# A change to a kernel

A Trainium2 kernel in Tile for eight cores. Each change is traced through the code before it is run; then its result is given, and at the end why.

## The inputs

From the reference program:

~~~python
kernel_name = 'mk_recurrent_d1_jaxref_r4_7b965c'
~~~

The reference program's inputs, by name, type and shape, before any split over the cores:

~~~text
L0_attn_x: bfloat16 [4, 1024, 256]
L0_attn_time_mix_k: bfloat16 [256]
L0_attn_time_mix_v: bfloat16 [256]
L0_attn_time_mix_r: bfloat16 [256]
L0_attn_time_decay: bfloat16 [256]
L0_attn_time_first: bfloat16 [256]
L0_attn_Wk: bfloat16 [256, 256]
L0_attn_Wv: bfloat16 [256, 256]
L0_attn_Wr: bfloat16 [256, 256]
L0_attn_Wo: bfloat16 [256, 256]
L0_attn_ln_w: bfloat16 [256]
L0_attn_ln_b: bfloat16 [256]
L0_ffn_router_weight: bfloat16 [8, 256]
L0_ffn_correction_bias: bfloat16 [8]
L0_ffn_w_gate: bfloat16 [8, 256, 128]
L0_ffn_w_up: bfloat16 [8, 256, 128]
L0_ffn_w_down: bfloat16 [8, 128, 256]
L0_ffn_sw_gate: bfloat16 [256, 128]
L0_ffn_sw_up: bfloat16 [256, 128]
L0_ffn_sw_down: bfloat16 [128, 256]
~~~

## The kernel

This version passes the check below.

~~~python
import contextlib
import concourse.bass as bass
from concourse import mybir
from concourse.libnrt import PhysicalAddress, get_dma_mask_from_physical, logical_to_physical_core_id
from concourse.masks import make_identity
F32 = mybir.dt.float32
BF = mybir.dt.bfloat16
ALU = mybir.AluOpType
AF = mybir.ActivationFunctionType
AX = mybir.AxisListType
ET = mybir.EngineType
EPS = 1e-5
def input_shard_spec():
    return {"L0_attn_x": (("core_a", "core_b"), "hbm", None)}
def route(arm, rank, engines):
    lg = arm.logical - arm.logical % 8 + rank
    pd = logical_to_physical_core_id(lg, arm.node_id_4, trn_type="TRN2")
    pa = PhysicalAddress.from_phys(pd, node_id=arm.node_id_4)
    free = get_dma_mask_from_physical(int(arm) % 128, pd)
    mine = [e for e in range(16) if free >> e & 1][:engines]
    assert len(mine) == engines
    return dict(pid=pa.pnc, routing_id=pa.rid, dma_engine_mask=sum(1 << e for e in mine))
def kernel(tc, ins, outs):
    nc = tc.nc
    with contextlib.ExitStack() as st:
        body(tc, nc, ins, outs[0], st)
def body(tc, nc, ins, out, st):
    V, S, P, T, Y = nc.vector, nc.scalar, nc.gpsimd, nc.tensor, nc.sync
    NE = 8
    x = ins["L0_attn_x"][:, :, :].flatten_outer_dims()
    cp = st.enter_context(tc.sbuf_pool(name="const", bufs=1))
    wk = st.enter_context(tc.sbuf_pool(name="work", bufs=4))
    pt = st.enter_context(tc.psum_pool(name="pt", bufs=2))
    pm = st.enter_context(tc.psum_pool(name="pm", bufs=4))
    pf = st.enter_context(tc.psum_pool(name="pf", bufs=2))
    dp = st.enter_context(tc.tile_pool(name="dram", bufs=1, space=bass.MemoryType.DRAM))
    st.enter_context(tc.manual_schedule(engines={ET.PE, ET.Activation, ET.DVE, ET.Pool, ET.SP}))
    def sb(shape, name, dt=F32):
        return cp.tile(shape, dt, name=name)
    stp = sb([128, 2], "stp")
    hal = sb([128, 2], "hal", BF)
    rec = sb([128, 8, 4, 256], "rec", BF)
    nh = sb([128, 2, 4], "nh")
    V.memset(nh[:], -0.5)
    P.memset(stp[:], 0.0)
    P.memset(hal[:], 0.0)
    cc = st.enter_context(tc.collective(replica_groups=[list(range(8))], shared_outs=[stp[:], hal[:], rec[:]], sems=6))
    wn = sb([128, 4, 2, 256], "wn", BF)
    vec = sb([128, 7, 2], "vec", BF)
    rwn = sb([8, 256], "rwn", BF)
    xt = sb([128, 4, 256], "xt", BF)
    cb = sb([128, 8], "cb", BF)
    sg, su = sb([128, 2, 128], "sg", BF), sb([128, 2, 128], "su", BF)
    wg, wu = sb([128, 8, 2, 128], "wg", BF), sb([128, 8, 2, 128], "wu", BF)
    sd, wd = sb([128, 256], "sd", BF), sb([128, 8, 256], "wd", BF)
    def ldw(i, nm):
        Y.dma_start(out=wn[:, i, :, :], in_=ins["L0_attn_" + nm][:, :].rearrange("(p k) c -> p k c", k=2))
    def ldv(i, nm):
        Y.dma_start(out=vec[:, i, :], in_=ins["L0_attn_" + nm][:].rearrange("(p k) -> p k", k=2))
    Y.dma_start(out=xt[:], in_=x.rearrange("(j p) c -> p j c", j=4))
    ldv(5, "time_decay")
    ldv(6, "time_first")
    Y.dma_start(out=rwn[:], in_=ins["L0_ffn_router_weight"][:, :])
    ldw(0, "Wk")
    ldv(0, "time_mix_k")
    ldv(1, "ln_w")
    ldv(2, "ln_b")
    Y.dma_start(out=cb[:], in_=ins["L0_ffn_correction_bias"][:].unsqueeze(0).broadcast_to([128, 8]))
    ldw(2, "Wr")
    ldv(3, "time_mix_r")
    ldw(1, "Wv")
    ldv(4, "time_mix_v")
    ldw(3, "Wo")
    junk = sb([128, 512], "junk", BF)
    V.memset(junk[:], 0.0)
    ident = sb([128, 128], "ident", BF)
    make_identity(nc, ident[:])
    ones = sb([128, 128], "ones", BF)
    P.memset(ones[:], 1.0)
    P.dma_start(out=sg[:], in_=ins["L0_ffn_sw_gate"][:, :].rearrange("(p k) i -> p k i", k=2))
    P.dma_start(out=su[:], in_=ins["L0_ffn_sw_up"][:, :].rearrange("(p k) i -> p k i", k=2))
    P.dma_start(out=wg[:], in_=ins["L0_ffn_w_gate"][:, :, :].rearrange("e (p k) i -> p e k i", k=2))
    P.dma_start(out=wu[:], in_=ins["L0_ffn_w_up"][:, :, :].rearrange("e (p k) i -> p e k i", k=2))
    P.dma_start(out=sd[:], in_=ins["L0_ffn_sw_down"][:, :])
    P.dma_start(out=wd[:], in_=ins["L0_ffn_w_down"][:, :, :].rearrange("e i h -> i e h"))
    dmy = sb([128, 1], "dmy")
    decay, first = sb([128, 2], "decay"), sb([128, 2], "first")
    S.activation(dmy[:], nh[:, 0, 0:1], AF.Exp)
    S.activation(decay[:], vec[:, 5, :], AF.Exp, scale=-1.0)
    S.activation(first[:], vec[:, 6, :], AF.Exp)
    S.activation(dmy[:], junk[:, 0:1], AF.Sqrt)
    warm = pm.tile([128, 512], F32, name="mm")
    def heat(n):
        for _ in range(n):
            T.matmul(warm[:], junk[:, 0:128], junk[:], start=True, stop=True)
    vf = sb([128, 7, 2], "vf")
    om = sb([128, 3, 2], "om")
    w1 = sb([128, 3, 2, 256], "w1", BF)
    w2 = sb([128, 3, 2, 256], "w2", BF)
    wo = sb([128, 2, 256], "wo", BF)
    def wT(i):
        ps = pt.tile([128, 2, 256], BF, name="tp")
        for k in range(2):
            for r in range(2):
                T.transpose(ps[:, k, r * 128:(r + 1) * 128], wn[:, i, r, k::2], ident[:])
        return ps
    vslot = {0: 0, 1: 4, 2: 3}
    def wev(i, ps, w, k, eng="S"):
        o, sc_ = (w1, vf[:, vslot[i], k:k + 1]) if w == 1 else (w2, om[:, i, k:k + 1])
        if eng == "S":
            S.activation(o[:, i, k, :], ps[:, k, :], AF.Identity, scale=sc_)
        else:
            V.tensor_scalar(o[:, i, k, :], ps[:, k, :], sc_, None, ALU.mult)
    def mixv(i):
        V.tensor_copy(vf[:, vslot[i], :], vec[:, vslot[i], :])
        V.tensor_scalar(om[:, i, :], vec[:, vslot[i], :], -1.0, 1.0, ALU.mult, ALU.add)
    heat(5)
    xps = pt.tile([128, 2, 512], BF, name="tp")
    for j in range(4):
        for k in range(2):
            T.transpose(xps[:, k, j * 128:(j + 1) * 128], xt[:, j, k::2], ident[:])
    rps = pf.tile([128, 2, 8], BF, name="ffn")
    for k in range(2):
        T.transpose(rps[:, k, :], rwn[:, k::2], ident[0:8, 0:8])
    kps = wT(0)
    heat(3)
    xT = sb([128, 2, 512], "xT", BF)
    S.copy(xT[:, :, 0:256], xps[:, :, 0:256])
    bst = sb([128, 4, 6], "bst")
    mv = sb([128, 4, 2], "mv")
    va = sb([128, 2, 4], "va")
    rs = sb([128, 2, 4], "rs")
    xn = sb([128, 4, 256], "xn", BF)
    xr = sb([128, 4, 256], "xr", BF)
    V.bn_stats(bst[:, 0, :], xt[:, 0, :])
    V.tensor_scalar(decay[:], decay[:], 1.0, None, ALU.add)
    V.bn_stats(bst[:, 1, :], xt[:, 1, :])
    V.bn_aggr(mv[:, 0, :], bst[:, 0, :])
    V.reciprocal(decay[:], decay[:])
    V.bn_stats(bst[:, 2, :], xt[:, 2, :])
    V.bn_aggr(mv[:, 1, :], bst[:, 1, :])
    V.bn_stats(bst[:, 3, :], xt[:, 3, :])
    V.bn_aggr(mv[:, 2, :], bst[:, 2, :])
    rwT = sb([128, 2, 8], "rwT", BF)
    V.tensor_copy(rwT[:], rps[:])
    V.bn_aggr(mv[:, 3, :], bst[:, 3, :])
    mixv(0)
    V.tensor_scalar(va[:, 0, :], mv[:, :, 1], EPS, None, ALU.add)
    V.tensor_scalar(va[:, 1, :], mv[:, :, 1], 1.0 + EPS, EPS * EPS, ALU.mult, ALU.add)
    S.activation(va[:], va[:], AF.Sqrt)
    S.activation(dmy[:], junk[:, 0:1], AF.Silu)
    V.tensor_copy(xT[:, :, 256:512], xps[:, :, 256:512])
    V.reciprocal(rs[:], va[:])
    rs1, rs2 = rs[:, 0, :], rs[:, 1, :]
    lg = pf.tile([128, 512], F32, name="ffn")
    for k in range(2):
        T.matmul(lg[:, 32:40], ones[:], rwT[:, k, :], start=(k == 0), stop=(k == 1))
    for j in range(4):
        for k in range(2):
            T.matmul(lg[:, j * 8:(j + 1) * 8], xT[:, k, j * 128:(j + 1) * 128], rwT[:, k, :], start=(k == 0), stop=(k == 1))
    rps_r = wT(2)
    rws, l1, sc, sfc = sb([128, 8], "rws"), sb([128, 4, 8], "l1"), sb([128, 4, 8], "sc"), sb([128, 4, 8], "sfc")
    l1r = sb([128, 4, 8], "l1r")
    bc_e = lambda ap: ap.unsqueeze(2).broadcast_to([128, 4, 8])
    bc_j = lambda ap: ap.unsqueeze(1).broadcast_to([128, 4, 8])
    def xr_(j):
        V.tensor_scalar(xr[:, j, :], xt[:, j, :], mv[:, j, 0:1], rs2[:, j:j + 1], ALU.subtract, ALU.mult)
    def xn_(j, eng=V):
        eng.tensor_scalar(xn[:, j, :], xt[:, j, :], mv[:, j, 0:1], rs1[:, j:j + 1], ALU.subtract, ALU.mult)
    xr_(0)
    V.tensor_copy(rws[:], lg[:, 32:40])
    xr_(1)
    V.tensor_tensor(l1[:], bc_j(rws[:]), bc_e(mv[:, 0:4, 0]), ALU.mult)
    xr_(2)
    V.tensor_tensor(l1[:], lg[:, 0:32].rearrange("p (j e) -> p j e", e=8), l1[:], ALU.subtract)
    xr_(3)
    V.scalar_tensor_tensor(l1[:], l1[:], 1e-20, bc_e(rs1[:, 0:4]), ALU.add, ALU.mult)
    S.activation(sc[:], l1[:], AF.Silu)
    xn_(3, P)
    wev(0, kps, 1, 0)
    wev(0, kps, 2, 0)
    wev(0, kps, 1, 1, "V")
    V.tensor_copy(vf[:, 1:3, :], vec[:, 1:3, :])
    V.reciprocal(l1r[:], l1[:])
    wev(0, kps, 2, 1, "V")
    aT = sb([128, 2, 512], "aT", BF)
    nT = sb([128, 2, 512], "nT", BF)
    arp = [pm.tile([128, 512], BF, name="mm") for k in range(2)]
    for j in range(4):
        for k in range(2):
            T.transpose(arp[k][:, j * 128:(j + 1) * 128], xr[:, j, k::2], ident[:])
    heat(3)
    S.activation(aT[:, 0, :], arp[0][:], AF.Identity, bias=vf[:, 2, 0:1], scale=vf[:, 1, 0:1])
    V.tensor_tensor(sc[:], sc[:], l1r[:], ALU.mult)
    V.tensor_scalar(aT[:, 1, :], arp[1][:], vf[:, 1, 1:2], vf[:, 2, 1:2], ALU.mult, ALU.add)
    hc = sb([128, 2], "hc", BF)
    S.copy(hc[:], aT[:, :, 511])
    for arm in tc.SwitchCoreId([ET.Pool], n=512):
        r = arm.logical % 8
        if r % 2 == 0:
            cc.remote_dma(hal[:], hc[:], remote_sem=cc.sems[0], **route(arm, r + 1, NE))
        else:
            cc.wait_inc(cc.sems[0], NE, acquire=[hal[:]])
    def kvr(i, ds):
        pss = [pm.tile([128, 512], F32, name="mm") for d in ds]
        for k in range(2):
            for d, ps in zip(ds, pss):
                dd = slice(d * 128, (d + 1) * 128)
                T.matmul(ps[:], w1[:, i, k, dd], aT[:, k, :], start=(k == 0), stop=False, skip_group_check=True)
                T.matmul(ps[:, 1:512], w2[:, i, k, dd], aT[:, k, 0:511], start=False, stop=False, skip_group_check=True)
        for d, ps in zip(ds, pss):
            for k in range(2):
                T.matmul(ps[:, 0:1], w2[:, i, k, d * 128:(d + 1) * 128], hal[:, k:k + 1], start=False, stop=(k == 1), skip_group_check=True)
        return pss
    vps = wT(1)
    K0, K1 = kvr(0, [0, 1])
    hi, sm = sb([128, 8, 2], "hi"), sb([128, 8, 2], "sm")
    gs, g2, gm = sb([128, 8], "gs"), sb([128, 8], "g2"), sb([128, 4, 2], "gm")
    mk, m8, mr = sb([128, 4, 8], "mk"), sb([128, 4, 8], "m8"), sb([128, 4, 8], "mr")
    e0, dn, comb = sb([128, 4, 8], "e0"), sb([128, 4], "dn"), sb([128, 4, 8], "comb", BF)
    V.tensor_tensor(sfc[:], sc[:], bc_j(cb[:]), ALU.add)
    xn_(0)
    s4 = sfc[:].rearrange("p j (g q t) -> p (j g) q t", g=2, q=2)
    V.tensor_tensor(hi[:], s4[:, :, :, 0], s4[:, :, :, 1], ALU.max)
    V.tensor_tensor(sm[:], s4[:, :, :, 0], s4[:, :, :, 1], ALU.add)
    xn_(1)
    V.tensor_tensor(gs[:], hi[:, :, 0], hi[:, :, 1], ALU.add)
    V.tensor_tensor(g2[:], sm[:, :, 0], sm[:, :, 1], ALU.max)
    xn_(2)
    V.tensor_tensor(gs[:], gs[:], g2[:], ALU.max)
    mixv(2)
    gsv = gs[:].rearrange("p (j g) -> p j g", g=2)
    V.tensor_tensor(gm[:, :, 0], gsv[:, :, 0], gsv[:, :, 1], ALU.is_ge)
    V.tensor_tensor(gm[:, :, 1], gsv[:, :, 0], gsv[:, :, 1], ALU.is_lt)
    wev(2, rps_r, 1, 0, "V")
    nps = pf.tile([128, 2, 512], BF, name="ffn")
    for j in range(4):
        for k in range(2):
            T.transpose(nps[:, k, j * 128:(j + 1) * 128], xn[:, j, k::2], ident[:])
    V.tensor_tensor(mk[:].rearrange("p j (g q) -> p (j g) q", g=2), sfc[:].rearrange("p j (g q) -> p (j g) q", g=2),
                    gm[:].rearrange("p j g -> p (j g)").unsqueeze(2).broadcast_to([128, 8, 4]), ALU.mult)
    wev(2, rps_r, 1, 1, "V")
    for j in range(4):
        V.max(m8[:, j, :], mk[:, j, :])
    wev(2, rps_r, 2, 0, "V")
    V.memset(m8[:, :, 2:8], 1e30)
    wev(2, rps_r, 2, 1, "V")
    for j in range(4):
        V.match_replace(out=mr[:, j, :], in_to_replace=m8[:, j, :], in_values=mk[:, j, :], imm_value=-1e30)
    mixv(1)
    V.scalar_tensor_tensor(e0[:], mr[:], -1e30, sc[:], ALU.is_equal, ALU.mult)
    wev(1, vps, 1, 0, "V")
    V.tensor_reduce(dn[:], e0[:], AX.X, ALU.add)
    V.tensor_copy(nT[:, 0, :], nps[:, 0, :])
    V.tensor_scalar(dn[:], dn[:], 1e-20, None, ALU.add)
    V.tensor_copy(nT[:, 1, :], nps[:, 1, :])
    V.reciprocal(dn[:], dn[:])
    wev(1, vps, 1, 1, "V")
    V.tensor_tensor(comb[:], e0[:], bc_e(dn[:]), ALU.mult)
    Kb, Kf = sb([128, 2, 512], "Kb", BF), sb([128, 2, 512], "Kf", BF)
    Sl = sb([128, 2, 512], "Sl")
    se = sb([128, 2], "se")
    S.activation(Kf[:, 0, :], K0[:], AF.Identity, scale=first[:, 0:1])
    S.activation(Kf[:, 1, :], K1[:], AF.Identity, scale=first[:, 1:2])
    def scan(o, d, init):
        V.tensor_tensor_scan(o, decay[:, d:d + 1].broadcast_to([128, 512]), Kf[:, d, :], init, ALU.mult, ALU.add)
    wev(1, vps, 2, 0, "V")
    scan(Sl[:, 0, :], 0, 0.0)
    cps = pf.tile([8, 512], BF, name="ffn")
    for j in range(4):
        T.transpose(cps[:, j * 128:(j + 1) * 128], comb[:, j, :], ident[:])
    cT = sb([8, 512], "cT", BF)
    S.copy(cT[:], cps[:])
    wev(1, vps, 2, 1)
    S.copy(Kb[:, 0, :], K0[:])
    S.copy(Kb[:, 1, :], K1[:])
    cd = dp.tile([4, 8, 128], BF, name="cd")
    Y.dma_start(out=cd[:].rearrange("j e t -> e j t"), in_=cT[:].rearrange("e (j t) -> e j t", j=4))
    cB = sb([128, 4, 8, 128], "cB", BF)
    for j in range(4):
        Y.dma_start(out=cB[:, j, :, :], in_=cd[j:j + 1, :, :].broadcast_to([128, 8, 128]))
    scan(Sl[:, 1, :], 1, 0.0)
    V.tensor_copy(se[:], Sl[:, :, 511])
    for arm in tc.SwitchCoreId([ET.Pool], n=512):
        r = arm.logical % 8
        if r % 2 == 0:
            cc.remote_dma(stp[:], se[:], remote_sem=cc.sems[1], **route(arm, r + 1, NE))
        else:
            cc.wait_inc(cc.sems[1], NE, acquire=[stp[:]])
    hhs = {}
    def gu(j, u):
        tsl = slice(j * 128, (j + 1) * 128)
        es = [8] if u == 2 else range(4 * u, 4 * u + 4)
        n = len(es)
        gp = pm.tile([128, 4, 128], F32, name="mm")
        up = pm.tile([128, 4, 128], F32, name="mm")
        for dst, w, ws in ((gp, wg, sg), (up, wu, su)):
            for q, e in enumerate(es):
                for k in range(2):
                    lw = ws[:, k, :] if e == 8 else w[:, e, k, :]
                    T.matmul(dst[:, q, :], lw, nT[:, k, tsl], start=(k == 0), stop=(k == 1))
        a = wk.tile([128, 4, 128], BF, name="a")
        S.activation(a[:, 0:n, :], gp[:, 0:n, :], AF.Silu)
        hh = wk.tile([128, 4, 128], BF, name="hh" if u < 2 else "hs")
        hhs[j, u] = hh
        return lambda: V.tensor_tensor(hh[:, 0:n, :], a[:, 0:n, :], up[:, 0:n, :], ALU.mult)
    def cmul(j, u, eng):
        hcb = wk.tile([128, 4, 128], BF, name="hcb")
        eng.tensor_tensor(hcb[:], hhs[j, u][:], cB[:, j, 4 * u:4 * u + 4, :], ALU.mult)
        hhs[j, u] = hcb
    ffns = {}
    def down(j):
        ffns[j] = pf.tile([128, 256], F32, name="ffn")
        for e in [8] + list(range(8)):
            hh = hhs[j, 2] if e == 8 else hhs[j, e // 4]
            T.matmul(ffns[j][:], hh[:, 0 if e == 8 else e % 4, :], sd[:] if e == 8 else wd[:, e, :], start=e == 8, stop=e == 7)
    Rb, RV = sb([128, 2, 512], "Rb", BF), sb([128, 2, 512], "RV", BF)
    S2, zz = sb([128, 2, 512], "S2", BF), sb([128, 2, 512], "zz", BF)
    def zfin(d):
        scan(S2[:, d, :], d, stp[:, d:d + 1])
        V.tensor_tensor(zz[:, d, :], S2[:, d, :], Kb[:, d, :], ALU.add)
        V.tensor_tensor(zz[:, d, :], zz[:, d, :], RV[:, d, :], ALU.mult)
    ss = {}
    def ymat(j):
        y = pt.tile([128, 256], F32, name="tp")
        for d in range(2):
            T.matmul(y[:], zz[:, d, j * 128:(j + 1) * 128], wo[:, d, :], start=(d == 0), stop=(d == 1))
        s = wk.tile([128, 256], BF, name="s")
        V.tensor_tensor(s[:], y[:], xn[:, j, :], ALU.add)
        ss[j] = s
    def fin(j):
        g = wk.tile([128, 256], BF, name="g")
        S.activation(g[:], ffns[j][:], AF.Silu)
        V.tensor_tensor(ss[j][:], ss[j][:], g[:], ALU.mult)
        V.tensor_tensor(rec[:, 0, j, :], ss[j][:], xt[:, j, :], ALU.add)
    def send(j):
        for arm in tc.SwitchCoreId([ET.Pool], n=512):
            r = arm.logical % 8
            if r:
                cc.remote_dma(rec[:, r, j, :], rec[:, 0, j, :], remote_sem=cc.sems[2 + j], **route(arm, 0, NE))
            else:
                cc.wait_inc(cc.sems[2 + j], 7 * NE, acquire=[rec[:, 1:8, j, :]])
    ov = out[:, :, :].flatten_outer_dims().rearrange("(r j p) c -> p r j c", r=8, j=4)
    def store(j):
        Y.dma_start(out=ov[:, :, j, :], in_=rec[:, :, j, :], cond=(pid_s == 0))
    pid_s = nc.sync.partition_id()
    R0, R1 = kvr(2, [0, 1])
    ops = pt.tile([128, 2, 256], BF, name="tp")
    for r in range(2):
        for k in range(2):
            T.transpose(ops[:, r, k * 128:(k + 1) * 128], wn[:, 3, k, r::2], ident[:])
    for d, ps in enumerate((R0, R1)):
        S.activation(Rb[:, d, :], ps[:], AF.Tanh, scale=0.5)
    S.mul(wo[:].rearrange("d r (p k) -> d r k p", k=2), ops[:].rearrange("d r (k p) -> d r k p", k=2), 0.5)
    gu(0, 0)()
    V0, V1 = kvr(1, [0, 1])
    for d, ps in enumerate((V0, V1)):
        V.scalar_tensor_tensor(RV[:, d, :], Rb[:, d, :], 1.0, ps[:], ALU.add, ALU.mult)
    gu(0, 1)()
    gu(0, 2)()
    zfin(0)
    gu(1, 0)()
    zfin(1)
    cmul(0, 0, P)
    cmul(0, 1, P)
    gu(1, 1)()
    gu(1, 2)()
    cmul(1, 0, P)
    cmul(1, 1, P)
    for j in range(4):
        down(j)
        ymat(j)
        if j + 2 < 4:
            for u in range(3):
                gu(j + 2, u)()
            cmul(j + 2, 0, P)
            cmul(j + 2, 1, P)
        fin(j)
        send(j)
        store(j)
~~~

## The check

Each version is built for the chip and then run in the instruction-level simulator with its race detector on. The run must end, and the outputs must be finite and agree with the reference within bounds. A version can fail by a data race, a semaphore race, a deadlock, NaN or inf, wrong values, a read of memory that it has not written, or a refusal by the build. The simulator fills memory that was never written with NaN and refuses most reads of bytes that still belong to an earlier tile. Tile gives a tile its slot at its first write; tiles of one tag take their slots in the order in which the code first writes them, while other ready work may be reordered; a deadlock over slots is found when the kernel is built. The race detector takes semaphore waits and drains, with what follows from them, as order. Queue order serves between TensorE's matmuls and transposes, except in the row-tile case below; on another engine it does not order a compute instruction's write after an earlier compute instruction's read, whatever the distance. It also counts as data races, when nothing orders them, two engines on one PSUM bank and 32-partition quadrant, reads included; two matmuls from different row tiles of one tiling mode into one bank and quadrant; and two Pool instructions in which different Q7 cores both read or both write the same 16 partitions, the cores being counted from each operand's start partition. A wait on an engine's compute instruction covers its earlier compute instructions. Most reads of SBUF or PSUM bytes last written under another tensor's name are refused, padding included.

## Change 1, to the kernel above

~~~diff
--- before.py
+++ after.py
@@ -29,7 +29,7 @@
     NE = 8
     x = ins["L0_attn_x"][:, :, :].flatten_outer_dims()
     cp = st.enter_context(tc.sbuf_pool(name="const", bufs=1))
-    wk = st.enter_context(tc.sbuf_pool(name="work", bufs=4))
+    wk = st.enter_context(tc.sbuf_pool(name="work", bufs=8))
     pt = st.enter_context(tc.psum_pool(name="pt", bufs=2))
     pm = st.enter_context(tc.psum_pool(name="pm", bufs=4))
     pf = st.enter_context(tc.psum_pool(name="pf", bufs=2))
@@ -40,36 +40,37 @@
     stp = sb([128, 2], "stp")
     hal = sb([128, 2], "hal", BF)
     rec = sb([128, 8, 4, 256], "rec", BF)
-    nh = sb([128, 2, 4], "nh")
-    V.memset(nh[:], -0.5)
     P.memset(stp[:], 0.0)
     P.memset(hal[:], 0.0)
     cc = st.enter_context(tc.collective(replica_groups=[list(range(8))], shared_outs=[stp[:], hal[:], rec[:]], sems=6))
-    wn = sb([128, 4, 2, 256], "wn", BF)
+    wn = [sb([128, 2, 256], f"wn{i}", BF) for i in range(4)]
     vec = sb([128, 7, 2], "vec", BF)
     rwn = sb([8, 256], "rwn", BF)
-    xt = sb([128, 4, 256], "xt", BF)
+    xt = [sb([128, 2, 256], f"xt{h}", BF) for h in range(2)]
+    xj = lambda j: xt[j // 2][:, j % 2, :]
     cb = sb([128, 8], "cb", BF)
     sg, su = sb([128, 2, 128], "sg", BF), sb([128, 2, 128], "su", BF)
     wg, wu = sb([128, 8, 2, 128], "wg", BF), sb([128, 8, 2, 128], "wu", BF)
     sd, wd = sb([128, 256], "sd", BF), sb([128, 8, 256], "wd", BF)
     def ldw(i, nm):
-        Y.dma_start(out=wn[:, i, :, :], in_=ins["L0_attn_" + nm][:, :].rearrange("(p k) c -> p k c", k=2))
+        Y.dma_start(out=wn[i][:], in_=ins["L0_attn_" + nm][:, :].rearrange("(p k) c -> p k c", k=2))
     def ldv(i, nm):
         Y.dma_start(out=vec[:, i, :], in_=ins["L0_attn_" + nm][:].rearrange("(p k) -> p k", k=2))
-    Y.dma_start(out=xt[:], in_=x.rearrange("(j p) c -> p j c", j=4))
-    ldv(5, "time_decay")
-    ldv(6, "time_first")
+    xv = x.rearrange("(h j p) c -> h p j c", h=2, j=2)
+    for h in range(2):
+        Y.dma_start(out=xt[h][:], in_=xv[h])
     Y.dma_start(out=rwn[:], in_=ins["L0_ffn_router_weight"][:, :])
     ldw(0, "Wk")
     ldv(0, "time_mix_k")
     ldv(1, "ln_w")
     ldv(2, "ln_b")
-    Y.dma_start(out=cb[:], in_=ins["L0_ffn_correction_bias"][:].unsqueeze(0).broadcast_to([128, 8]))
     ldw(2, "Wr")
     ldv(3, "time_mix_r")
     ldw(1, "Wv")
+    Y.dma_start(out=cb[:], in_=ins["L0_ffn_correction_bias"][:].unsqueeze(0).broadcast_to([128, 8]))
     ldv(4, "time_mix_v")
+    ldv(5, "time_decay")
+    ldv(6, "time_first")
     ldw(3, "Wo")
     junk = sb([128, 512], "junk", BF)
     V.memset(junk[:], 0.0)
@@ -77,216 +78,140 @@
     make_identity(nc, ident[:])
     ones = sb([128, 128], "ones", BF)
     P.memset(ones[:], 1.0)
+    P.dma_start(out=wg[:], in_=ins["L0_ffn_w_gate"][:, :, :].rearrange("e (p k) i -> p e k i", k=2))
+    P.dma_start(out=wu[:], in_=ins["L0_ffn_w_up"][:, :, :].rearrange("e (p k) i -> p e k i", k=2))
     P.dma_start(out=sg[:], in_=ins["L0_ffn_sw_gate"][:, :].rearrange("(p k) i -> p k i", k=2))
     P.dma_start(out=su[:], in_=ins["L0_ffn_sw_up"][:, :].rearrange("(p k) i -> p k i", k=2))
-    P.dma_start(out=wg[:], in_=ins["L0_ffn_w_gate"][:, :, :].rearrange("e (p k) i -> p e k i", k=2))
-    P.dma_start(out=wu[:], in_=ins["L0_ffn_w_up"][:, :, :].rearrange("e (p k) i -> p e k i", k=2))
     P.dma_start(out=sd[:], in_=ins["L0_ffn_sw_down"][:, :])
-    P.dma_start(out=wd[:], in_=ins["L0_ffn_w_down"][:, :, :].rearrange("e i h -> i e h"))
+    even = nc.vector.partition_id() % 2 == 0
     dmy = sb([128, 1], "dmy")
-    decay, first = sb([128, 2], "decay"), sb([128, 2], "first")
-    S.activation(dmy[:], nh[:, 0, 0:1], AF.Exp)
-    S.activation(decay[:], vec[:, 5, :], AF.Exp, scale=-1.0)
-    S.activation(first[:], vec[:, 6, :], AF.Exp)
     S.activation(dmy[:], junk[:, 0:1], AF.Sqrt)
     warm = pm.tile([128, 512], F32, name="mm")
     def heat(n):
         for _ in range(n):
             T.matmul(warm[:], junk[:, 0:128], junk[:], start=True, stop=True)
-    vf = sb([128, 7, 2], "vf")
-    om = sb([128, 3, 2], "om")
-    w1 = sb([128, 3, 2, 256], "w1", BF)
-    w2 = sb([128, 3, 2, 256], "w2", BF)
+    vf = sb([128, 2, 2], "vf")
+    mx = [sb([128, 2, 2], f"mx{i}") for i in range(3)]
+    ww = [sb([128, 2, 2, 256], f"ww{i}", BF) for i in range(3)]
     wo = sb([128, 2, 256], "wo", BF)
     def wT(i):
         ps = pt.tile([128, 2, 256], BF, name="tp")
         for k in range(2):
             for r in range(2):
-                T.transpose(ps[:, k, r * 128:(r + 1) * 128], wn[:, i, r, k::2], ident[:])
+                T.transpose(ps[:, k, r * 128:(r + 1) * 128], wn[i][:, r, k::2], ident[:])
         return ps
     vslot = {0: 0, 1: 4, 2: 3}
-    def wev(i, ps, w, k, eng="S"):
-        o, sc_ = (w1, vf[:, vslot[i], k:k + 1]) if w == 1 else (w2, om[:, i, k:k + 1])
+    def wev(i, ps, ks, eng):
+        for k in ks:
+            for w in range(2):
+                o, sc_ = ww[i][:, w, k, :], mx[i][:, w, k:k + 1]
+                if eng == "S":
+                    S.activation(o, ps[:, k, :], AF.Identity, scale=sc_)
+                else:
+                    V.tensor_scalar(o, ps[:, k, :], sc_, None, ALU.mult)
+    def mixv(i, eng):
         if eng == "S":
-            S.activation(o[:, i, k, :], ps[:, k, :], AF.Identity, scale=sc_)
+            S.copy(mx[i][:, 0, :], vec[:, vslot[i], :])
+            S.activation(mx[i][:, 1, :], vec[:, vslot[i], :], AF.Identity, scale=-1.0, bias=1.0)
         else:
-            V.tensor_scalar(o[:, i, k, :], ps[:, k, :], sc_, None, ALU.mult)
-    def mixv(i):
-        V.tensor_copy(vf[:, vslot[i], :], vec[:, vslot[i], :])
-        V.tensor_scalar(om[:, i, :], vec[:, vslot[i], :], -1.0, 1.0, ALU.mult, ALU.add)
-    heat(5)
-    xps = pt.tile([128, 2, 512], BF, name="tp")
-    for j in range(4):
-        for k in range(2):
-            T.transpose(xps[:, k, j * 128:(j + 1) * 128], xt[:, j, k::2], ident[:])
-    rps = pf.tile([128, 2, 8], BF, name="ffn")
-    for k in range(2):
-        T.transpose(rps[:, k, :], rwn[:, k::2], ident[0:8, 0:8])
-    kps = wT(0)
-    heat(3)
-    xT = sb([128, 2, 512], "xT", BF)
-    S.copy(xT[:, :, 0:256], xps[:, :, 0:256])
+            V.tensor_copy(mx[i][:, 0, :], vec[:, vslot[i], :])
+            V.tensor_scalar(mx[i][:, 1, :], vec[:, vslot[i], :], -1.0, 1.0, ALU.mult, ALU.add)
     bst = sb([128, 4, 6], "bst")
     mv = sb([128, 4, 2], "mv")
     va = sb([128, 2, 4], "va")
     rs = sb([128, 2, 4], "rs")
     xn = sb([128, 4, 256], "xn", BF)
     xr = sb([128, 4, 256], "xr", BF)
-    V.bn_stats(bst[:, 0, :], xt[:, 0, :])
-    V.tensor_scalar(decay[:], decay[:], 1.0, None, ALU.add)
-    V.bn_stats(bst[:, 1, :], xt[:, 1, :])
-    V.bn_aggr(mv[:, 0, :], bst[:, 0, :])
-    V.reciprocal(decay[:], decay[:])
-    V.bn_stats(bst[:, 2, :], xt[:, 2, :])
-    V.bn_aggr(mv[:, 1, :], bst[:, 1, :])
-    V.bn_stats(bst[:, 3, :], xt[:, 3, :])
-    V.bn_aggr(mv[:, 2, :], bst[:, 2, :])
+    xT = sb([128, 2, 512], "xT", BF)
     rwT = sb([128, 2, 8], "rwT", BF)
+    heat(5)
+    xps = pt.tile([128, 2, 512], BF, name="tp")
+    for h in range(2):
+        for j in (2 * h, 2 * h + 1):
+            for k in range(2):
+                T.transpose(xps[:, k, j * 128:(j + 1) * 128], xj(j)[:, k::2], ident[:])
+        S.copy(xT[:, :, h * 256:(h + 1) * 256], xps[:, :, h * 256:(h + 1) * 256])
+    rps = pf.tile([128, 2, 8], BF, name="ffn")
+    for k in range(2):
+        T.transpose(rps[:, k, :], rwn[:, k::2], ident[0:8, 0:8])
+    for j in range(4):
+        V.bn_stats(bst[:, j, :], xj(j))
+        if j:
+            V.bn_aggr(mv[:, j - 1, :], bst[:, j - 1, :])
     V.tensor_copy(rwT[:], rps[:])
     V.bn_aggr(mv[:, 3, :], bst[:, 3, :])
-    mixv(0)
     V.tensor_scalar(va[:, 0, :], mv[:, :, 1], EPS, None, ALU.add)
     V.tensor_scalar(va[:, 1, :], mv[:, :, 1], 1.0 + EPS, EPS * EPS, ALU.mult, ALU.add)
     S.activation(va[:], va[:], AF.Sqrt)
     S.activation(dmy[:], junk[:, 0:1], AF.Silu)
-    V.tensor_copy(xT[:, :, 256:512], xps[:, :, 256:512])
-    V.reciprocal(rs[:], va[:])
-    rs1, rs2 = rs[:, 0, :], rs[:, 1, :]
-    lg = pf.tile([128, 512], F32, name="ffn")
+    lg = pf.tile([128, 5, 8], F32, name="ffn")
     for k in range(2):
-        T.matmul(lg[:, 32:40], ones[:], rwT[:, k, :], start=(k == 0), stop=(k == 1))
+        T.matmul(lg[:, 4, :], ones[:], rwT[:, k, :], start=(k == 0), stop=(k == 1))
     for j in range(4):
         for k in range(2):
-            T.matmul(lg[:, j * 8:(j + 1) * 8], xT[:, k, j * 128:(j + 1) * 128], rwT[:, k, :], start=(k == 0), stop=(k == 1))
-    rps_r = wT(2)
+            T.matmul(lg[:, j, :], xT[:, k, j * 128:(j + 1) * 128], rwT[:, k, :], start=(k == 0), stop=(k == 1))
+    wps = wT(0)
     rws, l1, sc, sfc = sb([128, 8], "rws"), sb([128, 4, 8], "l1"), sb([128, 4, 8], "sc"), sb([128, 4, 8], "sfc")
     l1r = sb([128, 4, 8], "l1r")
     bc_e = lambda ap: ap.unsqueeze(2).broadcast_to([128, 4, 8])
     bc_j = lambda ap: ap.unsqueeze(1).broadcast_to([128, 4, 8])
     def xr_(j):
-        V.tensor_scalar(xr[:, j, :], xt[:, j, :], mv[:, j, 0:1], rs2[:, j:j + 1], ALU.subtract, ALU.mult)
-    def xn_(j, eng=V):
-        eng.tensor_scalar(xn[:, j, :], xt[:, j, :], mv[:, j, 0:1], rs1[:, j:j + 1], ALU.subtract, ALU.mult)
+        V.tensor_scalar(xr[:, j, :], xj(j), mv[:, j, 0:1], rs2[:, j:j + 1], ALU.subtract, ALU.mult)
+    def xn_(j):
+        V.tensor_scalar(xn[:, j, :], xj(j), mv[:, j, 0:1], rs1[:, j:j + 1], ALU.subtract, ALU.mult)
+    V.reciprocal(rs[:], va[:])
+    rs1, rs2 = rs[:, 0, :], rs[:, 1, :]
+    V.tensor_copy(rws[:], lg[:, 4, :])
     xr_(0)
-    V.tensor_copy(rws[:], lg[:, 32:40])
+    V.tensor_tensor(l1[:], bc_j(rws[:]), bc_e(mv[:, :, 0]), ALU.mult)
     xr_(1)
-    V.tensor_tensor(l1[:], bc_j(rws[:]), bc_e(mv[:, 0:4, 0]), ALU.mult)
+    V.tensor_tensor(l1[:], lg[:, 0:4, :], l1[:], ALU.subtract)
     xr_(2)
-    V.tensor_tensor(l1[:], lg[:, 0:32].rearrange("p (j e) -> p j e", e=8), l1[:], ALU.subtract)
+    V.scalar_tensor_tensor(l1[:], l1[:], 1e-20, bc_e(rs1), ALU.add, ALU.mult)
     xr_(3)
-    V.scalar_tensor_tensor(l1[:], l1[:], 1e-20, bc_e(rs1[:, 0:4]), ALU.add, ALU.mult)
+    mixv(0, "S")
+    wev(0, wps, [0], "S")
     S.activation(sc[:], l1[:], AF.Silu)
-    xn_(3, P)
-    wev(0, kps, 1, 0)
-    wev(0, kps, 2, 0)
-    wev(0, kps, 1, 1, "V")
-    V.tensor_copy(vf[:, 1:3, :], vec[:, 1:3, :])
-    V.reciprocal(l1r[:], l1[:])
-    wev(0, kps, 2, 1, "V")
+    wev(0, wps, [1], "S")
+    V.tensor_copy(vf[:], vec[:, 1:3, :])
+    xn_(0)
+    heat(2)
     aT = sb([128, 2, 512], "aT", BF)
     nT = sb([128, 2, 512], "nT", BF)
     arp = [pm.tile([128, 512], BF, name="mm") for k in range(2)]
     for j in range(4):
         for k in range(2):
             T.transpose(arp[k][:, j * 128:(j + 1) * 128], xr[:, j, k::2], ident[:])
-    heat(3)
-    S.activation(aT[:, 0, :], arp[0][:], AF.Identity, bias=vf[:, 2, 0:1], scale=vf[:, 1, 0:1])
-    V.tensor_tensor(sc[:], sc[:], l1r[:], ALU.mult)
-    V.tensor_scalar(aT[:, 1, :], arp[1][:], vf[:, 1, 1:2], vf[:, 2, 1:2], ALU.mult, ALU.add)
+    rps_r = wT(2)
+    for k in range(2):
+        V.tensor_scalar(aT[:, k, :], arp[k][:], vf[:, 0, k:k + 1], vf[:, 1, k:k + 1], ALU.mult, ALU.add)
     hc = sb([128, 2], "hc", BF)
-    S.copy(hc[:], aT[:, :, 511])
+    V.tensor_copy(hc[:], aT[:, :, 511])
+    V.reciprocal(l1r[:], l1[:])
     for arm in tc.SwitchCoreId([ET.Pool], n=512):
         r = arm.logical % 8
         if r % 2 == 0:
             cc.remote_dma(hal[:], hc[:], remote_sem=cc.sems[0], **route(arm, r + 1, NE))
         else:
             cc.wait_inc(cc.sems[0], NE, acquire=[hal[:]])
-    def kvr(i, ds):
-        pss = [pm.tile([128, 512], F32, name="mm") for d in ds]
-        for k in range(2):
-            for d, ps in zip(ds, pss):
+    P.dma_start(out=wd[:], in_=ins["L0_ffn_w_down"][:, :, :].rearrange("e i h -> i e h"))
+    mixv(2, "S")
+    wev(2, rps_r, [0, 1], "S")
+    decay, first = sb([128, 2], "decay"), sb([128, 2], "first")
+    tv, sl, sln = sb([128, 2, 2], "tv"), sb([128, 2, 2], "sl"), sb([128, 2, 2], "sln")
+    def kvr_main(i, pss, ks):
+        for k in ks:
+            for d, ps in enumerate(pss):
                 dd = slice(d * 128, (d + 1) * 128)
-                T.matmul(ps[:], w1[:, i, k, dd], aT[:, k, :], start=(k == 0), stop=False, skip_group_check=True)
-                T.matmul(ps[:, 1:512], w2[:, i, k, dd], aT[:, k, 0:511], start=False, stop=False, skip_group_check=True)
-        for d, ps in zip(ds, pss):
+                T.matmul(ps[:], ww[i][:, 0, k, dd], aT[:, k, :], start=(k == 0), stop=False, skip_group_check=True)
+                T.matmul(ps[:, 1:512], ww[i][:, 1, k, dd], aT[:, k, 0:511], start=False, stop=False, skip_group_check=True)
+    def kvr_halo(i, pss):
+        for d, ps in enumerate(pss):
             for k in range(2):
-                T.matmul(ps[:, 0:1], w2[:, i, k, d * 128:(d + 1) * 128], hal[:, k:k + 1], start=False, stop=(k == 1), skip_group_check=True)
-        return pss
+                T.matmul(ps[:, 0:1], ww[i][:, 1, k, d * 128:(d + 1) * 128], hal[:, k:k + 1], start=False, stop=(k == 1), skip_group_check=True)
+    Kp = [pm.tile([128, 512], F32, name="mm") for d in range(2)]
+    kvr_main(0, Kp, [0, 1])
     vps = wT(1)
-    K0, K1 = kvr(0, [0, 1])
-    hi, sm = sb([128, 8, 2], "hi"), sb([128, 8, 2], "sm")
-    gs, g2, gm = sb([128, 8], "gs"), sb([128, 8], "g2"), sb([128, 4, 2], "gm")
-    mk, m8, mr = sb([128, 4, 8], "mk"), sb([128, 4, 8], "m8"), sb([128, 4, 8], "mr")
-    e0, dn, comb = sb([128, 4, 8], "e0"), sb([128, 4], "dn"), sb([128, 4, 8], "comb", BF)
-    V.tensor_tensor(sfc[:], sc[:], bc_j(cb[:]), ALU.add)
-    xn_(0)
-    s4 = sfc[:].rearrange("p j (g q t) -> p (j g) q t", g=2, q=2)
-    V.tensor_tensor(hi[:], s4[:, :, :, 0], s4[:, :, :, 1], ALU.max)
-    V.tensor_tensor(sm[:], s4[:, :, :, 0], s4[:, :, :, 1], ALU.add)
-    xn_(1)
-    V.tensor_tensor(gs[:], hi[:, :, 0], hi[:, :, 1], ALU.add)
-    V.tensor_tensor(g2[:], sm[:, :, 0], sm[:, :, 1], ALU.max)
-    xn_(2)
-    V.tensor_tensor(gs[:], gs[:], g2[:], ALU.max)
-    mixv(2)
-    gsv = gs[:].rearrange("p (j g) -> p j g", g=2)
-    V.tensor_tensor(gm[:, :, 0], gsv[:, :, 0], gsv[:, :, 1], ALU.is_ge)
-    V.tensor_tensor(gm[:, :, 1], gsv[:, :, 0], gsv[:, :, 1], ALU.is_lt)
-    wev(2, rps_r, 1, 0, "V")
-    nps = pf.tile([128, 2, 512], BF, name="ffn")
-    for j in range(4):
-        for k in range(2):
-            T.transpose(nps[:, k, j * 128:(j + 1) * 128], xn[:, j, k::2], ident[:])
-    V.tensor_tensor(mk[:].rearrange("p j (g q) -> p (j g) q", g=2), sfc[:].rearrange("p j (g q) -> p (j g) q", g=2),
-                    gm[:].rearrange("p j g -> p (j g)").unsqueeze(2).broadcast_to([128, 8, 4]), ALU.mult)
-    wev(2, rps_r, 1, 1, "V")
-    for j in range(4):
-        V.max(m8[:, j, :], mk[:, j, :])
-    wev(2, rps_r, 2, 0, "V")
-    V.memset(m8[:, :, 2:8], 1e30)
-    wev(2, rps_r, 2, 1, "V")
-    for j in range(4):
-        V.match_replace(out=mr[:, j, :], in_to_replace=m8[:, j, :], in_values=mk[:, j, :], imm_value=-1e30)
-    mixv(1)
-    V.scalar_tensor_tensor(e0[:], mr[:], -1e30, sc[:], ALU.is_equal, ALU.mult)
-    wev(1, vps, 1, 0, "V")
-    V.tensor_reduce(dn[:], e0[:], AX.X, ALU.add)
-    V.tensor_copy(nT[:, 0, :], nps[:, 0, :])
-    V.tensor_scalar(dn[:], dn[:], 1e-20, None, ALU.add)
-    V.tensor_copy(nT[:, 1, :], nps[:, 1, :])
-    V.reciprocal(dn[:], dn[:])
-    wev(1, vps, 1, 1, "V")
-    V.tensor_tensor(comb[:], e0[:], bc_e(dn[:]), ALU.mult)
-    Kb, Kf = sb([128, 2, 512], "Kb", BF), sb([128, 2, 512], "Kf", BF)
-    Sl = sb([128, 2, 512], "Sl")
-    se = sb([128, 2], "se")
-    S.activation(Kf[:, 0, :], K0[:], AF.Identity, scale=first[:, 0:1])
-    S.activation(Kf[:, 1, :], K1[:], AF.Identity, scale=first[:, 1:2])
-    def scan(o, d, init):
-        V.tensor_tensor_scan(o, decay[:, d:d + 1].broadcast_to([128, 512]), Kf[:, d, :], init, ALU.mult, ALU.add)
-    wev(1, vps, 2, 0, "V")
-    scan(Sl[:, 0, :], 0, 0.0)
-    cps = pf.tile([8, 512], BF, name="ffn")
-    for j in range(4):
-        T.transpose(cps[:, j * 128:(j + 1) * 128], comb[:, j, :], ident[:])
-    cT = sb([8, 512], "cT", BF)
-    S.copy(cT[:], cps[:])
-    wev(1, vps, 2, 1)
-    S.copy(Kb[:, 0, :], K0[:])
-    S.copy(Kb[:, 1, :], K1[:])
-    cd = dp.tile([4, 8, 128], BF, name="cd")
-    Y.dma_start(out=cd[:].rearrange("j e t -> e j t"), in_=cT[:].rearrange("e (j t) -> e j t", j=4))
-    cB = sb([128, 4, 8, 128], "cB", BF)
-    for j in range(4):
-        Y.dma_start(out=cB[:, j, :, :], in_=cd[j:j + 1, :, :].broadcast_to([128, 8, 128]))
-    scan(Sl[:, 1, :], 1, 0.0)
-    V.tensor_copy(se[:], Sl[:, :, 511])
-    for arm in tc.SwitchCoreId([ET.Pool], n=512):
-        r = arm.logical % 8
-        if r % 2 == 0:
-            cc.remote_dma(stp[:], se[:], remote_sem=cc.sems[1], **route(arm, r + 1, NE))
-        else:
-            cc.wait_inc(cc.sems[1], NE, acquire=[stp[:]])
     hhs = {}
     def gu(j, u):
         tsl = slice(j * 128, (j + 1) * 128)
@@ -315,10 +240,119 @@
             hh = hhs[j, 2] if e == 8 else hhs[j, e // 4]
             T.matmul(ffns[j][:], hh[:, 0 if e == 8 else e % 4, :], sd[:] if e == 8 else wd[:, e, :], start=e == 8, stop=e == 7)
     Rb, RV = sb([128, 2, 512], "Rb", BF), sb([128, 2, 512], "RV", BF)
-    S2, zz = sb([128, 2, 512], "S2", BF), sb([128, 2, 512], "zz", BF)
-    def zfin(d):
-        scan(S2[:, d, :], d, stp[:, d:d + 1])
-        V.tensor_tensor(zz[:, d, :], S2[:, d, :], Kb[:, d, :], ALU.add)
+    SS, zz = sb([128, 2, 512], "SS", BF), sb([128, 2, 512], "zz", BF)
+    hi, sm = sb([128, 8, 2], "hi"), sb([128, 8, 2], "sm")
+    gs, g2, gm = sb([128, 8], "gs"), sb([128, 8], "g2"), sb([128, 4, 2], "gm")
+    mk, m8, mr = sb([128, 4, 8], "mk"), sb([128, 4, 8], "m8"), sb([128, 4, 8], "mr")
+    e0, dn, comb = sb([128, 4, 8], "e0"), sb([128, 4], "dn"), sb([128, 4, 8], "comb", BF)
+    V.tensor_tensor(sc[:], sc[:], l1r[:], ALU.mult)
+    xn_(1)
+    V.tensor_tensor(sfc[:], sc[:], bc_j(cb[:]), ALU.add)
+    s4 = sfc[:].rearrange("p j (g q t) -> p (j g) q t", g=2, q=2)
+    xn_(2)
+    V.tensor_tensor(hi[:], s4[:, :, :, 0], s4[:, :, :, 1], ALU.max)
+    V.tensor_tensor(sm[:], s4[:, :, :, 0], s4[:, :, :, 1], ALU.add)
+    xn_(3)
+    nps = pf.tile([128, 2, 512], BF, name="ffn")
+    for k in range(2):
+        for j in range(4):
+            T.transpose(nps[:, k, j * 128:(j + 1) * 128], xn[:, j, k::2], ident[:])
+    kvr_halo(0, Kp)
+    Rp = [pm.tile([128, 512], F32, name="mm") for d in range(2)]
+    kvr_main(2, Rp, [0, 1])
+    kvr_halo(2, Rp)
+    V.tensor_tensor(gs[:], hi[:, :, 0], hi[:, :, 1], ALU.add)
+    V.tensor_tensor(g2[:], sm[:, :, 0], sm[:, :, 1], ALU.max)
+    mixv(1, "V")
+    V.tensor_tensor(gs[:], gs[:], g2[:], ALU.max)
+    gsv = gs[:].rearrange("p (j g) -> p j g", g=2)
+    V.tensor_scalar(tv[:], vec[:, 5:7, :], 1e-20, None, ALU.add)
+    V.tensor_tensor(gm[:, :, 0], gsv[:, :, 0], gsv[:, :, 1], ALU.is_ge)
+    V.tensor_tensor(gm[:, :, 1], gsv[:, :, 0], gsv[:, :, 1], ALU.is_lt)
+    S.activation(sl[:], tv[:], AF.Silu)
+    S.activation(sln[:], tv[:], AF.Silu, scale=-1.0)
+    wev(1, vps, [0], "V")
+    V.tensor_tensor(mk[:].rearrange("p j (g q) -> p (j g) q", g=2), sfc[:].rearrange("p j (g q) -> p (j g) q", g=2),
+                    gm[:].rearrange("p j g -> p (j g)").unsqueeze(2).broadcast_to([128, 8, 4]), ALU.mult)
+    V.tensor_copy(nT[:, 0, :], nps[:, 0, :])
+    for j in range(4):
+        V.max(m8[:, j, :], mk[:, j, :])
+    V.tensor_copy(nT[:, 1, :], nps[:, 1, :])
+    V.memset(m8[:, :, 2:8], 1e30)
+    V.reciprocal(decay[:], tv[:, 0, :])
+    V.reciprocal(first[:], sln[:, 1, :])
+    for j in range(4):
+        V.match_replace(out=mr[:, j, :], in_to_replace=m8[:, j, :], in_values=mk[:, j, :], imm_value=-1e30)
+    V.tensor_tensor(decay[:], sl[:, 0, :], decay[:], ALU.mult)
+    V.scalar_tensor_tensor(first[:], sl[:, 1, :], -1.0, first[:], ALU.mult, ALU.mult)
+    Kb, Kf = sb([128, 2, 512], "Kb", BF), sb([128, 2, 512], "Kf", BF)
+    for d in range(2):
+        S.activation(Kf[:, d, :], Kp[d][:], AF.Identity, scale=first[:, d:d + 1])
+        S.copy(Kb[:, d, :], Kp[d][:])
+    for d in range(2):
+        S.activation(Rb[:, d, :], Rp[d][:], AF.Tanh, scale=0.5)
+    V.scalar_tensor_tensor(e0[:], mr[:], -1e30, sc[:], ALU.is_equal, ALU.mult)
+    wev(1, vps, [1], "V")
+    V.tensor_reduce(dn[:], e0[:], AX.X, ALU.add)
+    V.tensor_scalar(dn[:], dn[:], 1e-20, None, ALU.add)
+    V.reciprocal(dn[:], dn[:])
+    V.tensor_tensor(comb[:], e0[:], bc_e(dn[:]), ALU.mult)
+    hh00 = gu(0, 0)
+    hh01 = gu(0, 1)
+    cps = pt.tile([8, 512], BF, name="tp")
+    for j in range(4):
+        T.transpose(cps[:, j * 128:(j + 1) * 128], comb[:, j, :], ident[:])
+    cT = sb([8, 512], "cT", BF)
+    S.copy(cT[:], cps[:])
+    cd = dp.tile([4, 8, 128], BF, name="cd")
+    Y.dma_start(out=cd[:].rearrange("j e t -> e j t"), in_=cT[:].rearrange("e (j t) -> e j t", j=4))
+    cB = sb([128, 4, 8, 128], "cB", BF)
+    for j in range(4):
+        Y.dma_start(out=cB[:, j, :, :], in_=cd[j:j + 1, :, :].broadcast_to([128, 8, 128]))
+    Vp = [pf.tile([128, 512], F32, name="ffn") for d in range(2)]
+    kvr_main(1, Vp, [0, 1])
+    kvr_halo(1, Vp)
+    hh02 = gu(0, 2)
+    se = sb([128, 2], "se")
+    def scan(d, init):
+        V.tensor_tensor_scan(SS[:, d, :], decay[:, d:d + 1].broadcast_to([128, 512]), Kf[:, d, :], init, ALU.mult, ALU.add)
+    with tc.If(even):
+        scan(0, 0.0)
+    hh00()
+    hh01()
+    with tc.If(even):
+        scan(1, 0.0)
+        V.tensor_copy(se[:], SS[:, :, 511])
+    for arm in tc.SwitchCoreId([ET.Pool], n=512):
+        r = arm.logical % 8
+        if r % 2 == 0:
+            cc.remote_dma(stp[:], se[:], remote_sem=cc.sems[1], **route(arm, r + 1, NE))
+        else:
+            cc.wait_inc(cc.sems[1], NE, acquire=[stp[:]])
+    hh02()
+    hh10 = gu(1, 0)
+    for d in range(2):
+        V.scalar_tensor_tensor(RV[:, d, :], Rb[:, d, :], 1.0, Vp[d][:], ALU.add, ALU.mult)
+    ops = pt.tile([128, 2, 256], BF, name="tp")
+    for r in range(2):
+        for k in range(2):
+            T.transpose(ops[:, r, k * 128:(k + 1) * 128], wn[3][:, k, r::2], ident[:])
+    S.mul(wo[:].rearrange("d r (p k) -> d r k p", k=2), ops[:].rearrange("d r (k p) -> d r k p", k=2), 0.5)
+    hh10()
+    gu(1, 1)()
+    gu(1, 2)()
+    with tc.If(even == 0):
+        for d in range(2):
+            scan(d, stp[:, d:d + 1])
+    cmul(0, 0, P)
+    cmul(0, 1, P)
+    cmul(1, 0, P)
+    cmul(1, 1, P)
+    for u in range(3):
+        gu(2, u)()
+    for d in range(2):
+        V.tensor_tensor(zz[:, d, :], SS[:, d, :], Kb[:, d, :], ALU.add)
+    for d in range(2):
         V.tensor_tensor(zz[:, d, :], zz[:, d, :], RV[:, d, :], ALU.mult)
     ss = {}
     def ymat(j):
@@ -332,7 +366,7 @@
         g = wk.tile([128, 256], BF, name="g")
         S.activation(g[:], ffns[j][:], AF.Silu)
         V.tensor_tensor(ss[j][:], ss[j][:], g[:], ALU.mult)
-        V.tensor_tensor(rec[:, 0, j, :], ss[j][:], xt[:, j, :], ALU.add)
+        V.tensor_tensor(rec[:, 0, j, :], ss[j][:], xj(j), ALU.add)
     def send(j):
         for arm in tc.SwitchCoreId([ET.Pool], n=512):
             r = arm.logical % 8
@@ -341,40 +375,28 @@
             else:
                 cc.wait_inc(cc.sems[2 + j], 7 * NE, acquire=[rec[:, 1:8, j, :]])
     ov = out[:, :, :].flatten_outer_dims().rearrange("(r j p) c -> p r j c", r=8, j=4)
+    pid_s = nc.sync.partition_id()
     def store(j):
         Y.dma_start(out=ov[:, :, j, :], in_=rec[:, :, j, :], cond=(pid_s == 0))
-    pid_s = nc.sync.partition_id()
-    R0, R1 = kvr(2, [0, 1])
-    ops = pt.tile([128, 2, 256], BF, name="tp")
-    for r in range(2):
-        for k in range(2):
-            T.transpose(ops[:, r, k * 128:(k + 1) * 128], wn[:, 3, k, r::2], ident[:])
-    for d, ps in enumerate((R0, R1)):
-        S.activation(Rb[:, d, :], ps[:], AF.Tanh, scale=0.5)
-    S.mul(wo[:].rearrange("d r (p k) -> d r k p", k=2), ops[:].rearrange("d r (k p) -> d r k p", k=2), 0.5)
-    gu(0, 0)()
-    V0, V1 = kvr(1, [0, 1])
-    for d, ps in enumerate((V0, V1)):
-        V.scalar_tensor_tensor(RV[:, d, :], Rb[:, d, :], 1.0, ps[:], ALU.add, ALU.mult)
-    gu(0, 1)()
-    gu(0, 2)()
-    zfin(0)
-    gu(1, 0)()
-    zfin(1)
-    cmul(0, 0, P)
-    cmul(0, 1, P)
-    gu(1, 1)()
-    gu(1, 2)()
-    cmul(1, 0, P)
-    cmul(1, 1, P)
-    for j in range(4):
-        down(j)
-        ymat(j)
-        if j + 2 < 4:
-            for u in range(3):
-                gu(j + 2, u)()
-            cmul(j + 2, 0, P)
-            cmul(j + 2, 1, P)
+    def tail(j):
         fin(j)
         send(j)
         store(j)
+    down(0)
+    ymat(0)
+    cmul(2, 0, P)
+    cmul(2, 1, P)
+    tail(0)
+    for u in range(3):
+        gu(3, u)()
+    down(1)
+    ymat(1)
+    cmul(3, 0, V)
+    cmul(3, 1, V)
+    tail(1)
+    ymat(2)
+    down(2)
+    tail(2)
+    ymat(3)
+    down(3)
+    tail(3)
~~~

### Trace

1. Diff, in order.
 - `work` goes from bufs 4 to 8.
 - `nh` is dropped. `wn` becomes four tiles and `xt` two halves reached through `xj`.
 - DMA order changes; the `wd` load moves behind the first `SwitchCoreId`.
 - `even` is a DVE partition-id expression.
 - `w1/w2/om` become `ww[i]` and `mx[i]`.
 - `xps` is evacuated in halves by S; `lg` becomes [128,5,8].
 - `kvr` splits into main and halo parts.
 - `decay` and `first` come from Silu.
 - `Sl/S2` merge into bf16 `SS`, scanned in `tc.If(even)` or `tc.If(even == 0)`.
 - `cps` moves to tag "tp", `Vp` to "ffn"; the tail is unrolled.

2. `xt` and `wn`. `"(h j p) c -> h p j c"` with h=2, j=2 gives row 256h+128j+p. `xj(3)` is `xt[1][:, 1, :]`, rows 384–511, as before. `wn[i][:, r, k::2]` has the old 128 columns. Every `wn[i]` has its `ldw`, including 3 before `ops`. `vf` is now [128,2,2], filled from `vec[:, 1:3]`, so slots 0 and 1 are `ln_w` and `ln_b`; the `aT` lines use exactly these.

3. `xps` is 2·512·2 = 2048 bytes, one bank. PE transposes j=2,3 into it after S reads half 0. Is that a bank conflict? The columns are disjoint but the bank and quadrants are shared, and the Trainium skill says such overlap between two engines is an error. Tile serialises same-bank pairs of two engines within a tensor, so the second four transposes wait for the S copy, and nothing S needs there lies later on PE. Both halves of `xT` are written before the `lg` matmuls.

4. `lg`: five accumulation groups in one bank, each finished before the next starts. The Trainium skill says `first_mm` clears bits and keeps data, so finished groups survive. Bytes read are 0:4 and 4, all written.

5. Split `kvr`. For Kp: k=0 full width with start, then columns 1:512, then k=1, then column 0 from `hal` with stop on k=1. Other PE work between main and halo targets other banks (`vps`, `nps`), so Kp's bits stay set. `ww[i][:, 0]` is scaled by mix and `[:, 1]` by 1−mix: `scale=-1.0, bias=1.0` gives 1−x on S; ACTIVATE takes immediate scale and bias. All four (w,k) planes of ww0 and ww2 are written by S; ww1's k=0 and k=1 by V, before `kvr_main(1, ...)`.

6. Tag "mm", four slots. warm 0, arp0 1, arp1 2, Kp0 3, Kp1 0, Rp0 1, Rp1 2. `heat(2)` is the last warm use and precedes arp. Rp waits for the V `aT` evacuations, traced before it. gp00 takes 3 after S's Kf/Kb reads of Kp0, up00 takes 0; gp01 takes 1 and up01 2 after the Tanh pair. gp02 takes 3 (freed by Silu of gu(0,0)); up02 takes whichever is free first: 1, freed by Silu of gu(0,1), or 0, freed by `hh00()`, which stands later in the code. Can that cycle? V reaches `hh00()` after comb and the first If; these need Kf, decay and `mr`, none depending on gu(0,2). S has Silu00, Silu01 and `cT` ahead of Silu02, and `cT` needs only `comb` and earlier PE work. The slot is freed. gp10 and up10 are traced after `hh00()`, `hh01()` and `hh02()`, and gp11 and up11 after `hh10()`, so every earlier "mm" tile has its last reader earlier in the code. Later gu calls evacuate at once, so the cycle continues cleanly through gu(3,2).

7. Tag "ffn", two slots: rps 0, lg 1, nps 0, Vp0 1 (after `l1` reads), Vp1 0 (after both `nT` copies, which V issues before comb), ffns0 1 after RV, ffns1 0, ffns2 1 after `fin(0)`'s Silu, ffns3 0 after `fin(1)`. Tag "tp": xps 0, wps 1, rps_r 0, vps 1, cps 0, ops 1, y0–y3 alternating. cps waits for S `wev(2)`; ops waits for V `wev(1, vps, [1])`; both are earlier in code. No slot cycle appears.

8. `work` counts: hh 8 tiles, hs 4, hcb 8, s 4, g 4, all within eight; a has 12, the ninth reusing a slot freed by its V product. Bytes: four tags at 8 KiB and two at 4 KiB are 40 KiB, far below the limit beside constants.

9. Arithmetic of `decay`: silu(t)/t is sigmoid(t), equal to the removed 1/(1+exp(−t)). `first` is −silu(t)/silu(−t), which is σ(t)/σ(−t) = exp(t). At t=0, tv is 1e-20, silu ±5e-21, reciprocal about −2e20, product 1: finite in fp32. For tiny bf16 values it behaves alike. `sl` and `sln` precede the V reads and the Kf activations read `first` after them.

10. The Ifs. Even ranks run scan with init 0.0; formerly the second scan used `stp`, which stays at its memset 0 there. Odd ranks run it with the received `stp`. Complementary conditions write both `SS[:, d, :]` once on each rank, so `zz` reads no unwritten bytes. `se` is written only on even ranks, and only the `r % 2 == 0` arm reads it. Could the pair deadlock? An even rank's scan does not depend on its odd partner, so the send proceeds; the odd Pool waits `NE`=8 increments from eight engines, then V reads `stp`. Skipped waits and increments inside an If belong to Tile's branch handling; its lines are not printed. Only DVE instructions lie inside and the condition is a DVE value.

11. `se` now comes from bf16 `SS[:, :, 511]` rather than fp32: one relative rounding of about 2^-9 on the carry, the size of the rounding that S2 already had. The state within one scan is not broken, as each scan is one instruction.

12. Tail. down(0) needs Pool's cmul(0,·) and hs; cmul(2,·) precedes send(0) on Pool, so rank 0's wait does not block its own cmul. Other ranks send without needing rank 0. cmul(3,·) moves to V before down(3) and reads hh tiles already written. `pid_s` is defined before its first use. xn 0–3 are all written on V before `nps`. The moved `wd` load precedes down(0), and Tile adds its wait.

13. Weighing: no fault found. The riskiest new access is `SS` under the two branches and its cross-engine waits; the complementary `even` and `even == 0` lines cover every rank, with Tile producing the synchronisation. The half-evacuated `xps` bank is next and is closed by bank-level dependencies. The forecast is a pass, with residual doubt about If blocks under manual schedule.

Verdict before the run: it passes the check (chance of passing: 75 in 100).

### Result

The version passed the check.

## Why change 1 passed

A near version produced NaN or inf:

~~~text
concourse.bass_interp.WorkerFailure: Worker process crashed during simulation: 1 (exit code 1), 2 (exit code 1), 3 (exit code 1), 4 (exit code 1), 5 (exit code 1), 6 (exit code 1), 7 (exit code 1), 8 (exit code 1)
Worker 1 raised bass_rust.NonfiniteError: ffn_821 has 49152 nan elements, 75%
(The other workers' errors are in this exception's `raised`, and on stderr.)
~~~

From that version to this one:

~~~diff
--- before.py
+++ after.py
@@ -213,12 +213,4 @@
     kvr_main(0, Kp, [0, 1])
     vps = wT(1)
-    nps = pf.tile([128, 2, 512], BF, name="ffn")
-    for k in range(2):
-        for j in range(4):
-            T.transpose(nps[:, k, j * 128:(j + 1) * 128], xn[:, j, k::2], ident[:])
-    kvr_halo(0, Kp)
-    Rp = [pm.tile([128, 512], F32, name="mm") for d in range(2)]
-    kvr_main(2, Rp, [0, 1])
-    kvr_halo(2, Rp)
     hhs = {}
     def gu(j, u):
@@ -262,4 +254,12 @@
     V.tensor_tensor(sm[:], s4[:, :, :, 0], s4[:, :, :, 1], ALU.add)
     xn_(3)
+    nps = pf.tile([128, 2, 512], BF, name="ffn")
+    for k in range(2):
+        for j in range(4):
+            T.transpose(nps[:, k, j * 128:(j + 1) * 128], xn[:, j, k::2], ident[:])
+    kvr_halo(0, Kp)
+    Rp = [pm.tile([128, 512], F32, name="mm") for d in range(2)]
+    kvr_main(2, Rp, [0, 1])
+    kvr_halo(2, Rp)
     V.tensor_tensor(gs[:], hi[:, :, 0], hi[:, :, 1], ALU.add)
     V.tensor_tensor(g2[:], sm[:, :, 0], sm[:, :, 1], ALU.max)
~~~

The order of `xn` writes and `nps` transposes is where this version could most easily have broken. `xn_(0)` stands before the `arp` transposes; `xn_(1)`, `xn_(2)` and `xn_(3)` follow later on V, and only after `xn_(3)` does `T.transpose(nps[:, k, j * 128:(j + 1) * 128], xn[:, j, k::2], ident[:])` appear. Tile takes dependencies from the order in which the code is written, so all four slices are written and waited for.

In the near version the same loop stood directly after `vps = wT(1)`. There `xn_(0)` had been traced but the other three had not, so blocks j=1..3 read `xn` bytes never written, which the simulator fills with NaN; Tile could order the later writes only after those reads. The message names `ffn_821`, "49152 nan elements, 75%". `nps` carries tag "ffn", and one k-half of it is 128·512 = 65536 elements; three of four 128-column blocks are 3·128·128 = 49152. It likely is `nps`, caught at a read such as `V.tensor_copy(nT[:, 0, :], nps[:, 0, :])`. The moved halo and Rp matmuls do not explain that count.

The rule, that a reader traced before its writer gets no wait, comes from the code's order together with the message.

On a chip. No chip run of this version is shown, and a pass in the simulator leaves that open.

The trace in hindsight. Step 12 decided it with "xn 0–3 are all written on V before `nps`", in one clause; step 13 ranked `SS` as riskiest instead.

Step 10, "the odd Pool waits `NE`=8 increments", is false: `cc.wait_inc` executes nothing here, and the later accesses of `stp` wait for the 8. Step 12, "so rank 0's wait does not block its own cmul", rests on the same error: that wait holds no engine. Step 12, "Other ranks send without needing rank 0", is false for rank 1, whose `hal` and `stp` come from rank 0; rank 0's sends need no data back, so no cycle follows.

Step 10's branch handling rested on unprinted lines. The pass settles, in the simulator only, the doubt about If blocks under manual scheduling.

To carry over. When a change moves a block of readers in a Tile kernel, check that every slice they loop over is written earlier in the code, not just the first slice.
